# A change to a kernel

A Trainium2 kernel in raw Bass. Each change is traced through the code before it is run; then its result is given, and at the end why.

## The inputs

From the reference program:

~~~python
kernel_name = 'mk_xattn_ffn_d2_seqx_r4_b40b0f'
~~~

The reference program's inputs, by name, type and shape:

~~~text
x: float32 [2, 1024, 256]
ctx_1024: float32 [2, 77, 256]
mask_BxS2_bf1: bool [2, 77]
L0_xattn_Wq: float32 [256, 256]
L0_xattn_bq: float32 [256]
L0_xattn_Wk: float32 [256, 256]
L0_xattn_bk: float32 [256]
L0_xattn_Wv: float32 [256, 256]
L0_xattn_bv: float32 [256]
L0_xattn_Wo: float32 [256, 256]
L0_xattn_bo: float32 [256]
L0_xattn_rk_table: float32 [257, 16]
L0_xattn_rv_table: float32 [257, 16]
L0_ffn_router_weight: float32 [8, 256]
L0_ffn_router_bias: float32 [8]
L0_ffn_gate_up_proj: float32 [8, 256, 1024]
L0_ffn_gate_up_bias: float32 [8, 1024]
L0_ffn_down_proj: float32 [8, 512, 256]
L0_ffn_down_bias: float32 [8, 256]
L1_xattn_ln_x_g: float32 [256]
L1_xattn_ln_x_b: float32 [256]
L1_xattn_ln_l_g: float32 [256]
L1_xattn_ln_l_b: float32 [256]
L1_xattn_qn_g: float32 [64]
L1_xattn_kn_g: float32 [64]
L1_xattn_Wq: float32 [256, 1024]
L1_xattn_Wkv: float32 [256, 2048]
L1_xattn_Wout: float32 [1024, 256]
L1_xattn_bout: float32 [256]
L1_ffn_Wg: float32 [256, 8]
L1_ffn_W1: float32 [8, 256, 1024]
L1_ffn_b1: float32 [8, 1024]
L1_ffn_W2: float32 [8, 1024, 256]
L1_ffn_b2: float32 [8, 256]
~~~

## The kernel

This version passes the check below. Parts that the changes do not touch are left out, as marked.

~~~python
from contextlib import ExitStack, contextmanager
import concourse.bass as bass
from concourse import mybir
import numpy as np
F32 = mybir.dt.float32
F32R = mybir.dt.float32r
BF16 = mybir.dt.bfloat16
I32 = mybir.dt.int32
U32 = mybir.dt.uint32
U8 = mybir.dt.uint8
ALU = mybir.AluOpType
ACT = mybir.ActivationFunctionType
AX = mybir.AxisListType
P = 128
BATCH, SEQ, E = 2, 1024, 256
CTX = 77
TOKENS = BATCH * SEQ
TILES = TOKENS // P
EC = E // P
# ... lines 20 to 22 left out
REACH = 128
GROUP = P // D0
HEAD_GROUPS = H0 // GROUP
BAND = CTX + P - 1
V0 = D0 + 1
NEAR = 2
BANK = 512
NE = 8
TOPK = 2
SLOT_COLS = TOPK * TILES
BLOCKS = TOPK * TOKENS // P + NE
DUMP = TOPK * TOKENS
H1, D1 = 16, 64
KEYS = SEQ + CTX
KT_TILES = SEQ // P + 1
PAIRS = H1 // 2
# ... lines 39 to 45 left out
        self.engine, self.sem, self.n = engine, sem, 0
# ... lines 47 to 52 left out
def layer_norm(nc, name, src, dst, ident, dstT=None, gain=None, shift=None, store=None):
    with phase(nc) as ctx:
        sb = lambda n, s, d=F32: ctx.enter_context(nc.sbuf_tensor(f"{name}_{n}", s, d))
        sem = lambda n: nc.alloc_semaphore(f"{name}_{n}")
# ... lines 57 to 61 left out
        turned = [ctx.enter_context(nc.psum_tensor(f"{name}_turned{i}", [P, EC, P], F32)) for i in range(4)]
# ... lines 63 to 95 left out
        def _(act):
            for t in range(TILES if dstT is not None else 0):
# ... lines 98 to 101 left out
                else:
                    for c in range(EC):
                        ins = nc.scalar.activation(dstT[:, c, cols], turned[t % 4][:, c, :], ACT.Identity,
                                                   bias=shift[:, c:c + 1], scale=gain[:, c:c + 1])
# ... lines 106 to 130 left out
def layer0_attention(nc, I, xres, ident):
    with phase(nc) as ctx:
        sb = lambda n, s, d=F32: ctx.enter_context(nc.sbuf_tensor(f"a0_{n}", s, d))
        sem = lambda n: nc.alloc_semaphore(f"a0_{n}")
# ... lines 135 to 147 left out
        with ExitStack() as c2:
            sb2 = lambda n, s, d=F32: c2.enter_context(nc.sbuf_tensor(f"a0p_{n}", s, d))
# ... lines 150 to 153 left out
            W = {n: sb2(n, [P, EC, E]) for n in ("Wq", "Wk", "Wv")}
            ctxT = sb2("ctxT", [P, EC, BATCH * CTX])
# ... lines 156 to 167 left out
            step, bias_ready, tails = sem2("step"), sem2("bias_ready"), sem2("tails")
# ... lines 169 to 211 left out
                            ins = nc.tensor.matmul(pq[i % 4][:, :], W["Wq"][:, c, g * P:(g + 1) * P],
                                                   xnT[:, c, n * BANK:(n + 1) * BANK], start=c == 0, stop=c == EC - 1)
                        ins.then_inc(q_done, 1)
            @block.scalar
            def _(act):
# ... lines 217 to 221 left out
                for g in range(EC):
                    for n in range(TOKENS // BANK):
                        i = g * (TOKENS // BANK) + n
                        act.wait_ge(q_done, i + 1)
                        nc.scalar.activation(QT[:, g, n * BANK:(n + 1) * BANK], pq[i % 4][:, :], ACT.Identity,
                                             bias=bqs[:, g:g + 1], scale=D0 ** -0.5).then_inc(q_out, 1)
# ... lines 228 to 258 left out
        GB = GROUP // 2
        SB = H0 // GB
# ... lines 261 to 266 left out
        peak = sb("peak", [P, 2, H0])
        prob = sb("prob", [P, 3, CTX, H0])
        near_prob = sb("near_prob", [P, NN, CTX, H0])
        band_prob = sb("band_prob", [P, 2, BAND, H0])
        probT = sb("probT", [P, 2, GROUP, P])
        rsum = sb("rsum", [P, H0])
        O = sb("O", [P, H0, D0])
        OT = sb("OT", [P, EC, P])
        yb = sb("yb", [P, E])
        ps = ctx.enter_context(nc.psum_tensor("a0_ps", [P, SB, BANK], F32))
        pt = ctx.enter_context(nc.psum_tensor("a0_pt", [P, GROUP, P], F32))
        po = ctx.enter_context(nc.psum_tensor("a0_po", [P, H0, V0], F32))
        py = ctx.enter_context(nc.psum_tensor("a0_py", [P, BANK], F32))
# ... lines 280 to 284 left out
        o_out, ot_done, ot_out, y_done, y_out = (sem(n) for n in ("o_out", "ot_done", "ot_out", "y_done", "y_out"))
        step = sem("step")
# ... lines 287 to 295 left out
        ahead = [range(until[i - 1] if i else 1, until[i]) for i in range(TILES)]
# ... lines 297 to 323 left out
        def _(pe):
# ... lines 325 to 346 left out
            for i, t in enumerate(value_order):
# ... lines 348 to 351 left out
                for r, blocks in enumerate(rounds(t)):
# ... lines 353 to 356 left out
                    for j, (h, c) in enumerate(blocks):
                        if c is None:
                            ins = nc.tensor.transpose(pt[0:CTX, j, :], prob_of(t)[:, :, h], ident[:, :])
                        else:
                            rows = slice(c * (BAND // 2), (c + 1) * (BAND // 2))
# ... lines 362 to 368 left out
                    for j, (h, c) in enumerate(blocks):
                        rhs = vones[:, far, b, h, :] if c is None else rv[:, near_tiles.index(t) % NEAR, c, :]
                        rows = CTX if c is None else BAND // 2
# ... lines 372 to 386 left out
        def _(act):
# ... lines 388 to 403 left out
            for i, t in enumerate(value_order):
                for j in ahead[i]:
                    soft(j)
                for r, blocks in enumerate(rounds(t)):
# ... lines 408 to 410 left out
                    rows = CTX if blocks[0][1] is None else BAND // 2
# ... lines 412 to 416 left out
        def _(dve):
            s = Steps(dve, step)
            def shift(i):
                t = soft_order[i]
                dve.wait_ge(s_done, i + 1)
                src = ps[:, :, 0:GB * CTX].rearrange("p b (h k) -> p b h k", h=GB)
                if t in near_tiles:
# ... lines 424 to 429 left out
                    src = biased[:, :, :].rearrange("p (b h) k -> p b h k", b=SB)
# ... lines 431 to 452 left out
def route(nc, name, I, layer, xnT, lists):
    with phase(nc) as ctx:
        sb = lambda n, s, d=F32: ctx.enter_context(nc.sbuf_tensor(f"{name}_{n}", s, d))
        sem = lambda n: nc.alloc_semaphore(f"{name}_{n}")
# ... lines 457 to 460 left out
        before = sb("before", [P, P])
# ... lines 462 to 471 left out
        first = sb("first", [P, TILES])
# ... lines 473 to 481 left out
        part = sb("part", [P, 2, SLOT_COLS], I32)
# ... lines 483 to 497 left out
        loaded, step, shifted, exps = sem("loaded"), sem("step"), sem("shifted"), sem("exps")
# ... lines 499 to 533 left out
        def _(dve):
# ... lines 535 to 573 left out
            src, k = 0, 1
            while k < SLOT_COLS:
# ... lines 576 to 578 left out
                src, k = 1 - src, 2 * k
# ... lines 580 to 585 left out
            src, k = 0, 1
            while k < NE:
# ... lines 588 to 590 left out
                src, k = 1 - src, 2 * k
# ... lines 592 to 627 left out
def experts(nc, name, layer, ident, lists, xn_rows, y_rows, up, down, bup, bdown, weights_ready, ff):
# ... lines 629 to 633 left out
    with phase(nc) as ctx:
        sb = lambda n, s, d=F32: ctx.enter_context(nc.sbuf_tensor(f"{name}_{n}", s, d))
        sem = lambda n: nc.alloc_semaphore(f"{name}_{n}")
        ps = lambda n, s: ctx.enter_context(nc.psum_tensor(f"{name}_{n}", s, F32))
# ... lines 638 to 647 left out
        py = ps("py", [P, BANK])
# ... lines 649 to 652 left out
        step, gate_ready, sig_ready = sem("step"), sem("gate_ready"), sem("sig_ready")
        block = ctx.enter_context(nc.Block())
        def steps(engine, body):
# ... lines 656 to 721 left out
        def _(act):
# ... lines 723 to 727 left out
            def body(s, q, first, last):
# ... lines 729 to 736 left out
                if not isinstance(s, int) or s < BLOCKS:
# ... lines 738 to 740 left out
                    else:
# ... lines 742 to 744 left out
                        nc.scalar.activation(sig[:, :], h[:, q, 0:ff], ACT.Sigmoid, scale=1.702).then_inc(sig_ready, 1)
            steps(act, body)
        @block.vector
        def _(dve):
            v = nc.vector
            dve.wait_ge(weights_ready[0], weights_ready[1])
            def body(s, q, first, last):
# ... lines 752 to 768 left out
                if layer == 0 and (not isinstance(s, int) or s < BLOCKS):
# ... lines 770 to 772 left out
                    v.tensor_tensor(a[:, q, :], h[:, q, 0:ff], sig[:, :], ALU.mult).then_inc(step, 1)
                    dve.wait_ge(step, s * 2 + 2)
                    v.scalar_tensor_tensor(a[:, q, :], h[:, q, ff:], 1.0, a[:, q, :], ALU.add, ALU.mult).then_inc(a_done, 1)
            steps(dve, body)
def combine(nc, name, gates, y_rows, xres):
    with phase(nc) as ctx:
        got = [ctx.enter_context(nc.sbuf_tensor(f"{name}_got{i}", [P, TOPK, E], F32)) for i in range(4)]
        loaded = [nc.alloc_semaphore(f"{name}_loaded{i}") for i in range(4)]
        added, half = nc.alloc_semaphore(f"{name}_added"), nc.alloc_semaphore(f"{name}_half")
        rows = y_rows[0:DUMP, :].rearrange("(k t p) e -> t p k e", k=TOPK, p=P)
        block = ctx.enter_context(nc.Block())
        @block.sync
        def _(sp):
            for t in range(TILES):
                if t >= 4:
                    sp.wait_ge(added, t - 3)
                sp.dma_start(got[t % 4][:, :, :], rows[t]).then_inc(loaded[t % 4], 16)
        @block.vector
        def _(dve):
            for t in range(TILES):
                dve.wait_ge(loaded[t % 4], 16 * (t // 4 + 1))
                nc.vector.scalar_tensor_tensor(xres[:, t, :], got[t % 4][:, 0, :], gates[:, 0, t:t + 1], xres[:, t, :],
                                               ALU.mult, ALU.add).then_inc(half, 1)
                dve.wait_ge(half, t + 1)
                nc.vector.scalar_tensor_tensor(xres[:, t, :], got[t % 4][:, 1, :], gates[:, 1, t:t + 1], xres[:, t, :],
                                               ALU.mult, ALU.add).then_inc(added, 1)
def mixture(nc, I, xres, ident, layer):
# ... lines 800 to 806 left out
    y_rows = nc.dram_tensor(f"{name}_y_rows", [DUMP + BLOCKS * P, E], F32).ap()
    with phase(nc) as ctx:
        gates = ctx.enter_context(nc.sbuf_tensor(f"{name}_gates", [P, TOPK, TILES], F32))
        with ExitStack() as c2:
# ... lines 811 to 816 left out
            with nc.Block() as block:
                @block.sync
                def _(sp):
                    for e in range(NE):
                        sp.dma_start(up[:, e], I[wup][e].rearrange("(c p) n -> p c n", p=P)).then_inc(weights_loaded, 16)
                    sp.dma_start(bup[:, :, :].rearrange("p e n -> p (e n)"),
                                 I[wbup].to_broadcast([P, NE * E * 4])).then_inc(weights_loaded, 16)
                    sp.dma_start(bdown[:, :, :].rearrange("p e n -> p (e n)"),
                                 I[wbdown].to_broadcast([P, NE * E])).then_inc(weights_loaded, 16)
            with ExitStack() as c3:
                xn = c3.enter_context(nc.sbuf_tensor(f"{name}_xn", [P, TILES, E], F32))
                xnT = c3.enter_context(nc.sbuf_tensor(f"{name}_xnT", [P, EC, TOKENS], F32))
                layer_norm(nc, f"{name}ln", xres, xn, ident, xnT, store=xn_rows)
                route(nc, f"{name}r", I, layer, xnT, lists)
            down = sb("down", [P, NE, FC, E])
            with nc.Block() as block:
                @block.sync
                def _(sp):
                    for e in range(NE):
                        sp.dma_start(down[:, e], I[wdown][e].rearrange("(c p) n -> p c n", p=P)).then_inc(weights_loaded, 16)
            experts(nc, f"{name}e", layer, ident, lists, xn_rows, y_rows, up, down, bup, bdown,
                    (weights_loaded, 16 * (2 * NE + 2)), ff)
        combine(nc, f"{name}c", gates, y_rows, xres)
class Pair:
    def __init__(self, g, b, hp, parity):
        self.g, self.b, self.hp, self.parity = g, b, hp, parity
    def next(self):
# ... lines 844 to 870 stand in the diff
            for r in range(2):
                body(Pair(i * 2 + (b * PAIRS + r), b, i * 2 + r, r))
        for hp in (PAIRS - 2, PAIRS - 1):
            body(Pair(b * PAIRS + hp, b, hp, hp % 2))
def layer1_attention(nc, I, xres, ident):
    with phase(nc) as outer:
        o_rows = nc.dram_tensor("a1_o_rows", [TOKENS, H1 * D1], F32).ap()
        attn = outer.enter_context(ExitStack())
        sb = lambda n, s, d=F32: attn.enter_context(nc.sbuf_tensor(f"a1_{n}", s, d))
        sem = lambda n: nc.alloc_semaphore(f"a1_{n}")
        latT = sb("latT", [P, EC, TOKENS])
        ctxT = sb("ctxT", [P, EC, BATCH * CTX])
        Wq = sb("Wq", [P, EC, H1 * D1])
        Wkv = sb("Wkv", [P, EC, 2 * H1 * D1])
        valid = sb("valid", [CTX, BATCH])
        gamma = sb("gamma", [P, 1])
        with ExitStack() as c2:
            sb2 = lambda n, s, d=F32: c2.enter_context(nc.sbuf_tensor(f"a1n_{n}", s, d))
# ... lines 889 to 900 left out
            var, expo, rstd = sb2("var", [CTX, BATCH]), sb2("expo", [CTX, BATCH]), sb2("rstd", [CTX, BATCH])
            cn = sb2("cn", [CTX, BATCH, E])
            pc = c2.enter_context(nc.psum_tensor("a1_pc", [P, EC, BATCH, 128], F32))
            loaded, step, expo_set, var_done, rstd_done = (sem2(n) for n in ("loaded", "step", "expo_set", "var_done", "rstd_done"))
            cn_done, pc_done, ctxT_done, gamma_done = (sem2(n) for n in ("cn_done", "pc_done", "ctxT_done", "gamma_done"))
            with nc.Block() as block:
                @block.sync
                def _(sp):
                    for dst, src in ((lng, "ln_l_g"), (lnb, "ln_l_b"), (cng, "ln_x_g"), (cnb, "ln_x_b")):
                        sp.dma_start(dst[:, :], I[f"L1_xattn_{src}"]).then_inc(loaded, 16)
                    sp.dma_start(qg[:, :], I["L1_xattn_qn_g"]).then_inc(loaded, 16)
                    sp.dma_start(kg[:, :], I["L1_xattn_kn_g"]).then_inc(loaded, 16)
                    sp.dma_start(mask[:, :, :].rearrange("p b k -> p (b k)"),
                                 I["mask"].to_broadcast([P, BATCH * CTX])).then_inc(loaded, 16)
                    sp.dma_start(maskT[:, :], I["maskT"]).then_inc(loaded, 16)
                    sp.dma_start(c[:, :, :], I["ctx"].rearrange("b k e -> k b e")).then_inc(loaded, 16)
                    sp.dma_start(Wq[:, :, :], I["L1_xattn_Wq"].rearrange("(c p) n -> p c n", p=P)).then_inc(loaded, 16)
                    sp.dma_start(Wkv[:, :, :], I["L1_xattn_Wkv"].rearrange("(c p) n -> p c n", p=P)).then_inc(loaded, 16)
                    sp.wait_ge(loaded, 176)
                @block.gpsimd
                def _(pool):
# ... lines 922 to 924 left out
                    nc.gpsimd.tensor_tensor(rstd[:, :], var[:, :], expo[:, :], ALU.pow).then_inc(rstd_done, 1)
                @block.vector
                def _(dve):
# ... lines 928 to 938 left out
                    v.tensor_scalar(var[:, :], moments[:, :, 1], LN_EPS, None, ALU.add).then_inc(var_done, 1)
                    dve.wait_ge(rstd_done, 1)
                    for b in range(BATCH):
                        v.tensor_scalar(cn[:, b, :], c[:, b, :], moments[:, b, 0:1], rstd[:, b:b + 1],
                                        ALU.subtract, ALU.mult).then_inc(cn_done, 1)
                @block.tensor
                def _(pe):
                    pe.wait_ge(cn_done, BATCH)
                    for b in range(BATCH):
                        for e in range(EC):
                            ins = nc.tensor.transpose(pc[:, e, b, 0:CTX], cn[:, b, e * P:(e + 1) * P], ident[0:CTX, 0:CTX])
                    ins.then_inc(pc_done, 1)
                @block.scalar
                def _(act):
                    act.wait_ge(loaded, 176)
                    act.wait_ge(pc_done, 1)
                    for e in range(EC):
                        nc.scalar.activation(ctxT[:, e, :].rearrange("p (b k) -> p b k", b=BATCH), pc[:, e, :, 0:CTX],
                                             ACT.Identity, bias=cnb[:, e:e + 1], scale=cng[:, e:e + 1])
            layer_norm(nc, "a1lat", xres, lat, ident)
            layer_norm(nc, "a1ln", lat, lat2, ident, latT, gain=lng, shift=lnb)
            with nc.Block() as block:
                @block.vector
                def _(dve):
# ... lines 963 to 965 left out
                    for e in range(EC):
                        x = ctxT[:, e, :].rearrange("p (b k) -> p b k", b=BATCH)
                        y = stand_in[:, e, :].rearrange("p (b k) -> p b k", b=BATCH)
                        first = latT[:, e, :].rearrange("p (b s) -> p b s", b=BATCH)[:, :, 0:1].to_broadcast([P, BATCH, CTX])
                        s.mark(v.tensor_tensor(x, x, maskf[:, :, :], ALU.mult))
                        s.after(v.tensor_tensor(y, first, maskn[:, :, :], ALU.mult))
                        s.after(v.tensor_tensor(x, x, y, ALU.add))
        W2 = KEYS + 1
        S = SEQ // P
        KHL = sb("KHL", [P, 2, 2, 2, W2], F32R)
        QHL = sb("QHL", [P, 2, 2, SEQ], F32R)
        V1 = sb("V1", [P, 2, KT_TILES, 2, D1 + 1])
        knat, qnat = sb("knat", [P, KT_TILES, P]), sb("qnat", [P, S, P])
        ksq, qsq = sb("ksq", [P, KT_TILES, P]), sb("qsq", [P, S, P])
        kvar, qvar = sb("kvar", [P, KT_TILES * 2]), sb("qvar", [P, S * 2])
        kinv, qinv = sb("kinv", [P, KT_TILES * 2]), sb("qinv", [P, S * 2])
# ... lines 982 to 988 stand in the diff
        part_peak = sb("part_peak", [P, 2, 3])
# ... lines 990 to 996 stand in the diff
        khigh, qhigh, qlow, bank_filled, part_peaked, peaked = (
            sem(n) for n in ("khigh", "qhigh", "qlow", "bank_filled", "part_peaked", "peaked"))
        exped, turned, turned_act, turned_dve, weighed, rsum_done, o_out = (
            sem(n) for n in ("exped", "turned", "turned_act", "turned_dve", "weighed", "rsum_done", "o_out"))
        o_stored = [sem(f"o_stored{i}") for i in range(2)]
        NSET = 6
        block = attn.enter_context(nc.Block())
        @block.sync
        def _(sp):
            for i in range(2):
                sp.sem_inc(o_stored[i], 16)
            def body(pair):
                sp.wait_ge(o_out, pair.g * (UNITS // 2) + (UNITS // 2 + 2))
                rows = o_rows[pair.b * SEQ:(pair.b + 1) * SEQ, :].rearrange("(t p) n -> p t n", p=P)
                hp = pair.hp
                cols = bass.ds(hp * P, P)
                sp.dma_start(rows[:, :, cols], O[:, pair.parity, :, :]).then_inc(o_stored[pair.parity], 16)
            all_pairs(sp, body)
            for i in range(2):
                sp.wait_ge(o_stored[i], 16 * BATCH * PAIRS // 2 + 16)
        @block.gpsimd
        def _(pool):
            g_ = nc.gpsimd
            g_.memset(expo[:, :], -0.5).then_inc(set_up, 1)
            g_.memset(knat[:, KT_TILES - 1, :], 0.0).then_inc(set_up, 1)
            for p in range(2):
                for h in range(2):
                    g_.memset(V1[:, p, 0:S, h, D1:D1 + 1], 1.0).then_inc(set_up, 1)
# ... lines 1025 to 1042 stand in the diff
                        for d in range(2):
                            ins = g_.tensor_tensor(dup[:, :, h, d, :], src, scale, ALU.mult)
                    ins.then_inc(scaled, 1)
            body(Pair(0, 0, 0, 0), True)
# ... lines 1047 to 1188 stand in the diff
            v = nc.vector
            dve.sem_inc(o_out, 2)
            for p in range(2):
                for h in range(2):
                    for part in range(2):
# ... lines 1194 to 1224 stand in the diff
                n = pair.g * 2 + (j + 1)
                dve.wait_ge(squared, n)
# ... lines 1227 to 1264 stand in the diff
            sb3 = lambda n, s, d=F32: c3.enter_context(nc.sbuf_tensor(f"a1o_{n}", s, d))
            sem3 = lambda n: nc.alloc_semaphore(f"a1o_{n}")
            OC = H1 * D1 // P
            Wout, bout = sb3("Wout", [P, OC, E]), sb3("bout", [P, E])
            o = sb3("o", [P, 4, H1 * D1])
            oT = sb3("oT", [P, 2, OC, P])
            yb = sb3("yb", [P, 2, E])
            pT = [c3.enter_context(nc.psum_tensor(f"a1o_pT{i}", [P, OC, P], F32)) for i in range(2)]
            py = [c3.enter_context(nc.psum_tensor(f"a1o_py{i}", [P, BANK], F32)) for i in range(2)]
            w_loaded, t_done, t_out, y_done, y_out, added = (sem3(n) for n in ("w_loaded", "t_done", "t_out", "y_done", "y_out", "added"))
            o_loaded = [sem3(f"o_loaded{i}") for i in range(4)]
            with nc.Block() as block:
                @block.sync
                def _(sp):
                    sp.dma_start(Wout[:, :, :], I["L1_xattn_Wout"].rearrange("(c p) n -> p c n", p=P)).then_inc(w_loaded, 16)
                    sp.dma_start(bout[:, :], I["L1_xattn_bout"].to_broadcast([P, E])).then_inc(w_loaded, 16)
                    for t in range(TILES):
# ... lines 1282 to 1285 left out
                def _(pe):
                    def project(t):
                        pe.wait_ge(t_out, t + 1)
                        if t >= 2:
                            pe.wait_ge(y_out, t - 1)
                        for c in range(OC):
                            ins = nc.tensor.matmul(py[t % 2][:, 0:E], oT[:, t % 2, c, :], Wout[:, c, :],
                                                   start=c == 0, stop=c == OC - 1)
                        ins.then_inc(y_done, 1)
                    pe.wait_ge(w_loaded, 32)
                    for t in range(TILES):
# ... lines 1297 to 1299 left out
                        for c in range(OC):
                            ins = nc.tensor.transpose(pT[t % 2][:, c, :], o[:, t % 4, c * P:(c + 1) * P], ident[:, :])
# ... lines 1302 to 1306 left out
                def _(act):
                    for t in range(TILES):
# ... lines 1309 to 1311 left out
                        nc.scalar.activation(oT[:, t % 2, :, :], pT[t % 2][:, :, :], ACT.Copy).then_inc(t_out, 1)
# ... lines 1313 to 1328 left out
def lay_out(inputs):
# ... lines 1330 to 1339 left out
    rows = np.clip(np.arange(BAND)[None, :] - (P - 1) - P * np.arange(NEAR)[:, None], -REACH, REACH) + REACH
# ... lines 1341 to 1364 left out
def program(nc, I, out):
    with ExitStack() as ctx:
        xres = ctx.enter_context(nc.sbuf_tensor("xres", [P, TILES, E], F32))
        ident = ctx.enter_context(nc.sbuf_tensor("ident", [P, P], F32))
# ... lines 1369 to 1383 left out
~~~

## The check

Each version is built for the chip and then run in the instruction-level simulator with its race detector on. The run must end, and the outputs must be finite and agree with the reference within bounds. A version can fail by a data race, a semaphore race, a deadlock, NaN or inf, wrong values, a read of memory that it has not written, or a refusal by the build. The simulator fills memory that was never written with NaN and refuses most reads of bytes that still belong to an earlier tile.

## Change 1, to the kernel above

~~~diff
--- before.py
+++ after.py
@@ -844,27 +844,16 @@
         if isinstance(self.g, int):
             return Pair(self.g + 1, *divmod(self.g + 1, PAIRS), 1 - self.parity) if self.g + 1 < BATCH * PAIRS else None
         return Pair(self.g + 1, self.b, self.hp + 1, 1 - self.parity)
-PREPARE = ["K", "Q", "V", "K0", "K1", "Q0", "Q1"]
-ORDER = ["K", 0, 1, "Q", 2, 3, "V", 4, 5, 6, 7, "K0", 8, 9, "K1", 10, 11, "Q0", 12, "Q1", 13, 14, 15]
 UNITS = 2 * (SEQ // P)
-BY_ACT, BY_DVE = ("K", "Q", "V"), ("K0", "K1", "Q0", "Q1")
-def order(pair):
-    last = isinstance(pair.g, int) and pair.g == BATCH * PAIRS - 1
-    return [t for t in ORDER if isinstance(t, int)] if last else ORDER
-def ahead(pair, k, by):
-    k += by
-    if k >= len(order(pair)):
-        k -= len(order(pair))
-        pair = pair.next()
-        if pair is None:
-            return None
-    step = order(pair)[k]
-    return pair if isinstance(step, int) else pair.next(), step, (len(PREPARE) + pair.parity * len(ORDER) + k) % 2
-def prepared(pair, step):
-    return pair.g * len(PREPARE) + (PREPARE.index(step) + 1)
-def freed(pair, step):
-    by = BY_DVE if step in BY_DVE else BY_ACT
-    return pair.g * len(by) + (by.index(step) + 1)
+PIECES = ["Ka", "Kb", "c", "Qa", "Qb", "Va", "K0a", "K0b", "Kc", "K1a", "K1b", "Q0a", "Q1a", "Q0b", "Q1b", "Vb"]
+PROJECTED = ["Ka", "Kb", "c", "Qa", "Qb", "Va", "Vb"]
+KEY_TURNS = ["K0a", "K0b", "Kc", "K1a", "K1b"]
+QUERY_TURNS = ["Q0a", "Q1a", "Q0b", "Q1b"]
+TURNS = KEY_TURNS + QUERY_TURNS
+def count(pair, step, steps):
+    return pair.g * len(steps) + (steps.index(step) + 1)
+def ahead(pair, u, by):
+    return (pair, u + by) if u + by < UNITS else (pair.next(), u + by - UNITS)
 def all_pairs(engine, body):
     for b in range(BATCH):
         with engine.Fori(0, PAIRS // 2 - 1) as i:
@@ -982,7 +971,7 @@
         expo = sb("expo", [P, KT_TILES * 2])
         kdup = sb("kdup", [P, KT_TILES, 2, 2, D1])
         qdup = sb("qdup", [P, S, 2, 2, D1])
-        qgam = sb("qgam", [P, SEQ])
+        qgam = sb("qgam", [P, BANK])
         npeak = sb("npeak", [P, 2])
         prob = sb("prob", [P, 2, KEYS])
         probT = sb("probT", [P, 2, KT_TILES, P])
@@ -990,7 +979,8 @@
         rsum = sb("rsum", [P, 2, 2])
         O = sb("O", [P, 2, S, P])
         slot = [attn.enter_context(nc.psum_tensor(f"a1_slot{i}", [P, 3 * BANK], F32)) for i in range(2)]
-        po = [attn.enter_context(nc.psum_tensor(f"a1_po{i}", [P, 2, D1 + 1], F32)) for i in range(2)]
+        side = attn.enter_context(nc.psum_tensor("a1_side", [P, BANK], F32))
+        po = attn.enter_context(nc.psum_tensor("a1_po", [P, 2, 2, D1 + 1], F32))
         filled, act_freed, dve_freed = sem("filled"), sem("act_freed"), sem("dve_freed")
         set_up, padded, squared, meaned, powered, scaled, summed = (
             sem(n) for n in ("set_up", "padded", "squared", "meaned", "powered", "scaled", "summed"))
@@ -1025,18 +1015,18 @@
             pool.wait_ge(set_up, NSET)
             def body(pair, first):
                 n = pair.g
-                for nat, sq, step in ((knat, ksq, "K"), (qnat, qsq, "Q")):
-                    pool.wait_ge(act_freed, freed(pair, step))
+                for nat, sq, step in ((knat, ksq, "c"), (qnat, qsq, "Qb")):
+                    pool.wait_ge(act_freed, count(pair, step, PROJECTED))
                     if not first:
                         pool.wait_ge(meaned, n * 2)
                     g_.tensor_tensor(sq[:, :, :], nat[:, :, :], nat[:, :, :], ALU.mult).then_inc(squared, 1)
-                for j, (nat, dup, var, inv, last) in enumerate(((knat, kdup, kvar, kinv, "K1"), (qnat, qdup, qvar, qinv, "Q1"))):
+                for j, (nat, dup, var, inv, last) in enumerate(((knat, kdup, kvar, kinv, "K1b"), (qnat, qdup, qvar, qinv, "Q1b"))):
                     tiles = nat.shape[1]
                     pool.wait_ge(meaned, n * 2 + (j + 1))
                     g_.tensor_tensor(inv[:, :], var[:, :], expo[:, 0:2 * tiles], ALU.pow).then_inc(powered, 1)
                     pool.wait_ge(powered, n * 2 + (j + 1))
                     if not first:
-                        pool.wait_ge(filled, prepared(Pair(pair.g - 1, 0, 0, 0), last))
+                        pool.wait_ge(filled, count(Pair(pair.g - 1, 0, 0, 0), last, PIECES))
                     for h in range(2):
                         src = nat[:, :, h * D1:(h + 1) * D1]
                         scale = inv[:, :].rearrange("p (t h) -> p t h", h=2)[:, :, h:h + 1].to_broadcast([P, tiles, D1])
@@ -1047,142 +1037,154 @@
             body(Pair(1, 0, 0, 0), False)
             with pool.Fori(2, BATCH * PAIRS) as g:
                 body(Pair(g, 0, 0, 0), False)
+        HALF = S // 2
         @block.tensor
         def _(pe):
             t_ = nc.tensor
-            def await_read(pair, step):
-                if isinstance(step, int):
-                    n = pair.g * UNITS + (step + 1)
-                    pe.wait_ge(turned_act, n)
-                    pe.wait_ge(turned_dve, n)
+            def project(out, x, W, hp):
+                for c in range(EC):
+                    ins = t_.matmul(out, x[:, c, :], W[:, c, bass.ds(hp, P)], start=c == 0, stop=c == EC - 1)
+                return ins
+            def piece(pair, step):
+                k = PIECES.index(step)
+                if k or not (isinstance(pair.g, int) and pair.g == 0):
+                    before = PIECES[k - 1]
+                    owner = pair if k else Pair(pair.g - 1, 0, 0, 0)
+                    if before in PROJECTED:
+                        pe.wait_ge(act_freed, count(owner, before, PROJECTED))
+                    else:
+                        pe.wait_ge(dve_freed, count(owner, before, TURNS))
+                b, hp = pair.b, pair.hp
+                ctx = ctxT[:, :, b * CTX:(b + 1) * CTX]
+                lo = HALF if step.endswith("b") else 0
+                if step == "c":
+                    project(side[0:CTX, 0:P], ctx, Wkv, hp * P)
+                    ins = project(side[0:CTX, P:2 * P], ctx, Wkv, hp * P + H1 * D1)
+                elif step in PROJECTED:
+                    W, off = {"K": (Wkv, 0), "V": (Wkv, H1 * D1), "Q": (Wq, 0)}[step[0]]
+                    for j in range(HALF):
+                        t = b * S + lo + j
+                        ins = project(side[:, j * P:(j + 1) * P], latT[:, :, t * P:(t + 1) * P], W, hp * P + off)
                 else:
-                    pe.wait_ge(dve_freed if step in BY_DVE else act_freed, freed(pair, step))
-            def fill(pair, step, sl):
-                out = slot[sl]
-                b = pair.b
-                if step in BY_ACT:
-                    W, off = {"K": (Wkv, 0), "V": (Wkv, H1 * D1), "Q": (Wq, 0)}[step]
-                    hp = pair.hp
-                    for j in range(S if step == "Q" else KT_TILES):
-                        lhs = latT[:, :, b * SEQ + j * P:b * SEQ + (j + 1) * P] if j < S else ctxT[:, :, b * CTX:(b + 1) * CTX]
-                        for c in range(EC):
-                            ins = t_.matmul(out[0:P if j < S else CTX, j * P:(j + 1) * P], lhs[:, c, :],
-                                            W[:, c, bass.ds(hp * P + off, P)], start=c == 0, stop=c == EC - 1)
-                    ins.then_inc(filled, 1)
-                elif step in BY_DVE:
-                    h = int(step[1])
                     pe.wait_ge(scaled, pair.g * 2 + (1 if step[0] == "K" else 2))
                     dup = kdup if step[0] == "K" else qdup
-                    for j in range(S):
-                        ins = t_.transpose(out[:, j * P:(j + 1) * P], dup[:, j, h, :, :].rearrange("p a d -> p (a d)"), ident[:, :])
-                    if step[0] == "K":
-                        ins = t_.transpose(out[:, SEQ:KEYS], dup[0:CTX, S, h, :, :].rearrange("p a d -> p (a d)"),
-                                           ident[0:CTX, 0:CTX])
-                    ins.then_inc(filled, 1)
-                else:
-                    t, h = divmod(step, 2)
-                    if step == 0:
-                        pe.wait_ge(dve_freed, freed(pair, "K1"))
-                        pe.wait_ge(qlow, pair.g * 2 + 2)
-                    q = QHL[:, pair.parity, h, t * P:(t + 1) * P]
-                    for lo, hi in ((0, BANK), (BANK, SEQ), (SEQ, W2)):
-                        for part in range(2):
-                            ins = t_.matmul(out[:, lo:hi], q, KHL[:, pair.parity, h, part, lo:hi],
-                                            start=part == 0, stop=part == 1)
-                        ins.then_inc(bank_filled, 1)
-            def turn(pair, u, sl):
+                    if step == "Kc":
+                        for h in range(2):
+                            ins = t_.transpose(side[:, h * CTX:(h + 1) * CTX], dup[0:CTX, S, h, :, :].rearrange("p a d -> p (a d)"),
+                                               ident[0:CTX, 0:CTX])
+                    else:
+                        h = int(step[1])
+                        for j in range(HALF):
+                            ins = t_.transpose(side[:, j * P:(j + 1) * P], dup[:, lo + j, h, :, :].rearrange("p a d -> p (a d)"),
+                                               ident[:, :])
+                ins.then_inc(filled, 1)
+            def score(pair, u):
+                out = slot[u % 2]
+                t, h = divmod(u, 2)
+                if u == 0:
+                    pe.wait_ge(dve_freed, count(pair, "K1b", TURNS))
+                if u in (0, 1, 2 * HALF, 2 * HALF + 1):
+                    pe.wait_ge(qlow, count(pair, QUERY_TURNS[u % 2 + (2 if u >= 2 * HALF else 0)], QUERY_TURNS))
+                q = QHL[:, pair.parity, h, t * P:(t + 1) * P]
+                for lo, hi in ((0, BANK), (BANK, SEQ), (SEQ, W2)):
+                    for part in range(2):
+                        ins = t_.matmul(out[:, lo:hi], q, KHL[:, pair.parity, h, part, lo:hi],
+                                        start=part == 0, stop=part == 1)
+                    ins.then_inc(bank_filled, 1)
+            def turn(pair, u):
+                out = slot[u % 2]
                 pe.wait_ge(exped, pair.g * UNITS + (u + 1))
                 for j in range(S):
-                    ins = t_.transpose(slot[sl][:, j * P:(j + 1) * P], prob[:, u % 2, j * P:(j + 1) * P], ident[:, :])
+                    ins = t_.transpose(out[:, j * P:(j + 1) * P], prob[:, u % 2, j * P:(j + 1) * P], ident[:, :])
                     if j == BANK // P - 1:
                         ins.then_inc(turned, 1)
-                t_.transpose(slot[sl][0:CTX, SEQ:SEQ + P], prob[:, u % 2, SEQ:KEYS], ident[:, :]).then_inc(turned, 1)
+                t_.transpose(out[0:CTX, SEQ:SEQ + P], prob[:, u % 2, SEQ:KEYS], ident[:, :]).then_inc(turned, 1)
+            def await_copies(pair, u):
+                pe.wait_ge(turned_act, pair.g * UNITS + (u + 1))
+                pe.wait_ge(turned_dve, pair.g * UNITS + (u + 1))
             def weigh(pair, u):
-                n = pair.g * UNITS + (u + 1)
                 t, h = divmod(u, 2)
-                pe.wait_ge(turned_act, n)
-                pe.wait_ge(turned_dve, n)
+                if u == 0:
+                    pe.wait_ge(act_freed, count(pair, "Vb", PROJECTED))
+                await_copies(pair, u)
                 if h == 0:
                     pe.wait_ge(o_out, pair.g * S + (t + 1))
                 for j in range(KT_TILES):
                     rows = P if j < S else CTX
-                    ins = t_.matmul(po[t % 2][:, h, :], probT[0:rows, u % 2, j, :], V1[0:rows, pair.parity, j, h, :],
+                    ins = t_.matmul(po[:, t % 2, h, :], probT[0:rows, u % 2, j, :], V1[0:rows, pair.parity, j, h, :],
                                     start=j == 0, stop=j == S)
                 ins.then_inc(weighed, 1)
             start = Pair(0, 0, 0, 0)
+            for step in PIECES:
+                piece(start, step)
             pe.wait_ge(padded, 10)
-            for k, step in enumerate(PREPARE):
-                if k >= 2:
-                    await_read(start, PREPARE[k - 2])
-                fill(start, step, k % 2)
-            for k in range(2):
-                await_read(start, PREPARE[k - 2])
-                fill(*ahead(start, 0, k))
+            score(start, 0)
+            score(start, 1)
             def body(pair):
-                for k, step in enumerate(order(pair)):
-                    if isinstance(step, int):
-                        turn(pair, step, ahead(pair, k, 0)[2])
-                        if step > 0:
-                            weigh(pair, step - 1)
-                    if ahead(pair, k, 2):
-                        await_read(*ahead(pair, k, 0)[0:2])
-                        fill(*ahead(pair, k, 2))
-                    if step == UNITS - 1:
-                        weigh(pair, step)
+                after = pair.next()
+                for u in range(UNITS):
+                    turn(pair, u)
+                    if after:
+                        piece(after, PIECES[u])
+                    if u > 0:
+                        weigh(pair, u - 1)
+                    nxt = ahead(pair, u, 2)
+                    if nxt[0]:
+                        await_copies(pair, u)
+                        score(*nxt)
+                weigh(pair, UNITS - 1)
             all_pairs(pe, body)
         @block.scalar
         def _(act):
             a_ = nc.scalar
-            def read(pair, step, sl):
-                act.wait_ge(filled, prepared(pair, step))
-                src = slot[sl]
+            def piece(pair, step):
+                if step in QUERY_TURNS:
+                    return
+                act.wait_ge(filled, count(pair, step, PIECES))
                 first = isinstance(pair.g, int) and pair.g == 0
-                if step in BY_ACT:
-                    tiles = S if step == "Q" else KT_TILES
-                    view = src[:, 0:tiles * P].rearrange("p (t h d) -> p t h d", h=2, d=D1)
-                    if step == "V":
-                        V = V1[:, pair.parity]
-                        ok = valid[:, pair.b:pair.b + 1]
-                        if first:
-                            act.wait_ge(set_up, NSET)
-                        a_.activation(V[:, 0:S, :, 0:D1], view[:, 0:S], ACT.Copy)
-                        a_.activation(V[0:CTX, S, :, D1], ok.to_broadcast([CTX, 2]), ACT.Copy)
-                        a_.activation(V[0:CTX, S, :, 0:D1], view[0:CTX, S], ACT.Identity, scale=ok).then_inc(act_freed, 1)
-                        return
-                    nat = knat if step == "K" else qnat
+                lo = HALF if step.endswith("b") else 0
+                half = side[:, :].rearrange("p (t h d) -> p t h d", h=2, d=D1)
+                V = V1[:, pair.parity]
+                K = knat[:, :, :].rearrange("p t (h d) -> p t h d", h=2)
+                Q = qnat[:, :, :].rearrange("p t (h d) -> p t h d", h=2)
+                if step in ("Ka", "Qa"):
                     if first:
                         act.wait_ge(set_up, NSET)
                     else:
-                        act.wait_ge(scaled, pair.g * 2 - (1 if step == "K" else 0))
-                    nat = nat[:, :, :].rearrange("p t (h d) -> p t h d", h=2)
-                    ins = a_.activation(nat[:, 0:S], view[:, 0:S], ACT.Copy)
-                    if tiles > S:
-                        ins = a_.activation(nat[0:CTX, S], view[0:CTX, S], ACT.Copy)
-                    ins.then_inc(act_freed, 1)
-                elif step in ("K0", "K1"):
-                    a_.activation(KHL[:, pair.parity, int(step[1]), 0, 0:KEYS], src[:, 0:KEYS], ACT.Copy).then_inc(khigh, 1)
-            def exponentials(pair, u, sl):
+                        act.wait_ge(scaled, pair.g * 2 - (1 if step == "Ka" else 0))
+                if step == "c":
+                    ok = valid[:, pair.b:pair.b + 1]
+                    a_.activation(K[0:CTX, S], half[0:CTX, 0], ACT.Copy)
+                    a_.activation(V[0:CTX, S, :, D1], ok.to_broadcast([CTX, 2]), ACT.Copy)
+                    a_.activation(V[0:CTX, S, :, 0:D1], half[0:CTX, 1], ACT.Identity, scale=ok).then_inc(act_freed, 1)
+                elif step in PROJECTED:
+                    dst = {"K": K, "Q": Q}[step[0]][:, lo:lo + HALF] if step[0] != "V" else V[:, lo:lo + HALF, :, 0:D1]
+                    a_.activation(dst, half, ACT.Copy).then_inc(act_freed, 1)
+                elif step == "Kc":
+                    a_.activation(KHL[:, pair.parity, :, 0, SEQ:KEYS], side[:, 0:2 * CTX].rearrange("p (h k) -> p h k", h=2),
+                                  ACT.Copy).then_inc(khigh, 1)
+                else:
+                    a_.activation(KHL[:, pair.parity, int(step[1]), 0, lo * P:lo * P + BANK], side[:, :], ACT.Copy).then_inc(khigh, 1)
+            def exponentials(pair, u):
                 act.wait_ge(peaked, pair.g * UNITS + (u + 1))
-                a_.activation(prob[:, u % 2, :], slot[sl][:, 0:KEYS], ACT.Exp, bias=npeak[:, u % 2:u % 2 + 1]).then_inc(exped, 1)
-            def copy(pair, u, sl):
+                a_.activation(prob[:, u % 2, :], slot[u % 2][:, 0:KEYS], ACT.Exp, bias=npeak[:, u % 2:u % 2 + 1]).then_inc(exped, 1)
+            def copy(pair, u):
                 act.wait_ge(turned, (pair.g * UNITS + u) * 2 + 1)
-                a_.activation(probT[:, u % 2, 0:BANK // P, :], slot[sl][:, 0:BANK].rearrange("p (t q) -> p t q", q=P),
+                a_.activation(probT[:, u % 2, 0:BANK // P, :], slot[u % 2][:, 0:BANK].rearrange("p (t q) -> p t q", q=P),
                               ACT.Copy).then_inc(turned_act, 1)
             start = Pair(0, 0, 0, 0)
-            for k, step in enumerate(PREPARE):
-                read(start, step, k % 2)
-            assert ORDER[0] == "K" and ORDER[1] == 0
-            read(*ahead(start, 0, 0))
+            for step in PIECES:
+                piece(start, step)
+            exponentials(start, 0)
             def body(pair):
-                for k, step in enumerate(order(pair)):
-                    if isinstance(step, int):
-                        copy(*ahead(pair, k, 0))
-                    nxt = ahead(pair, k, 1)
-                    if nxt and isinstance(nxt[1], int):
+                after = pair.next()
+                for u in range(UNITS):
+                    copy(pair, u)
+                    nxt = ahead(pair, u, 1)
+                    if nxt[0]:
                         exponentials(*nxt)
-                    nxt = ahead(pair, k, 2)
-                    if nxt and not isinstance(nxt[1], int):
-                        read(*nxt)
+                    if after:
+                        piece(after, PIECES[u])
             all_pairs(act, body)
         @block.vector
         def _(dve):
@@ -1194,31 +1196,34 @@
                         v.memset(KHL[:, p, h, part, KEYS:W2].bitcast(F32), 0.0).then_inc(padded, 1)
             for i in range(2):
                 v.memset(slot[i][:, 2 * BANK:], 0.0).then_inc(padded, 1)
-            def read(pair, step, sl):
-                src = slot[sl]
-                if isinstance(step, int):
-                    n = (pair.g * UNITS + step) * 3
-                    part = part_peak[:, step % 2, :]
-                    for i, (lo, hi) in enumerate(((0, BANK), (BANK, SEQ), (SEQ, KEYS))):
-                        dve.wait_ge(bank_filled, n + (i + 1))
-                        v.tensor_reduce(part[:, i:i + 1], src[:, lo:hi], AX.X, ALU.max).then_inc(part_peaked, 1)
-                    dve.wait_ge(part_peaked, n + 3)
-                    v.tensor_reduce(npeak[:, step % 2:step % 2 + 1], part, AX.X, ALU.max, negate=True).then_inc(peaked, 1)
-                elif step in ("K0", "K1"):
-                    h = int(step[1])
-                    dve.wait_ge(khigh, pair.g * 2 + (h + 1))
-                    k = KHL[:, pair.parity, h]
-                    v.tensor_tensor(k[:, 1, 0:KEYS], src[:, 0:KEYS], k[:, 0, 0:KEYS], ALU.subtract).then_inc(dve_freed, 1)
-                elif step in ("Q0", "Q1"):
-                    h = int(step[1])
-                    q = QHL[:, pair.parity, h]
-                    dve.wait_ge(filled, prepared(pair, step))
-                    if h or not (isinstance(pair.g, int) and pair.g == 0):
-                        dve.wait_ge(qlow, pair.g * 2 + h)
-                    v.tensor_scalar(qgam[:, :], src[:, 0:SEQ], gamma[:, 0:1], None, ALU.mult).then_inc(dve_freed, 1)
-                    dve.wait_ge(dve_freed, freed(pair, step))
-                    v.tensor_copy(q[:, :], qgam[:, :]).then_inc(qhigh, 1)
-                    dve.wait_ge(qhigh, pair.g * 2 + (h + 1))
+            def peak(pair, u):
+                n = (pair.g * UNITS + u) * 3
+                part = part_peak[:, u % 2, :]
+                for i, (lo, hi) in enumerate(((0, BANK), (BANK, SEQ), (SEQ, KEYS))):
+                    dve.wait_ge(bank_filled, n + (i + 1))
+                    v.tensor_reduce(part[:, i:i + 1], slot[u % 2][:, lo:hi], AX.X, ALU.max).then_inc(part_peaked, 1)
+                dve.wait_ge(part_peaked, n + 3)
+                v.tensor_reduce(npeak[:, u % 2:u % 2 + 1], part, AX.X, ALU.max, negate=True).then_inc(peaked, 1)
+            def piece(pair, step):
+                lo = BANK if step.endswith("b") else 0
+                if step in KEY_TURNS:
+                    dve.wait_ge(khigh, count(pair, step, KEY_TURNS))
+                    if step == "Kc":
+                        K, src = KHL[:, pair.parity, :, :, SEQ:KEYS], side[:, 0:2 * CTX].rearrange("p (h k) -> p h k", h=2)
+                        v.tensor_tensor(K[:, :, 1], src, K[:, :, 0], ALU.subtract).then_inc(dve_freed, 1)
+                    else:
+                        K = KHL[:, pair.parity, int(step[1]), :, lo:lo + BANK]
+                        v.tensor_tensor(K[:, 1], side[:, :], K[:, 0], ALU.subtract).then_inc(dve_freed, 1)
+                elif step in QUERY_TURNS:
+                    n = count(pair, step, QUERY_TURNS)
+                    q = QHL[:, pair.parity, int(step[1]), lo:lo + BANK]
+                    dve.wait_ge(filled, count(pair, step, PIECES))
+                    if step != QUERY_TURNS[0] or not (isinstance(pair.g, int) and pair.g == 0):
+                        dve.wait_ge(qlow, n - 1)
+                    v.tensor_scalar(qgam[:, :], side[:, :], gamma[:, 0:1], None, ALU.mult).then_inc(dve_freed, 1)
+                    dve.wait_ge(dve_freed, count(pair, step, TURNS))
+                    v.tensor_copy(q, qgam[:, :]).then_inc(qhigh, 1)
+                    dve.wait_ge(qhigh, n)
                     v.tensor_tensor(q[D1:, :], qgam[D1:, :], q[D1:, :], ALU.subtract).then_inc(qlow, 1)
             def sums(pair, j):
                 sq, var = ((ksq, kvar), (qsq, qvar))[j]
@@ -1227,38 +1232,40 @@
                 v.tensor_reduce(var[:, :], sq[:, :, :].rearrange("p t (h d) -> p (t h) d", h=2), AX.X, ALU.add).then_inc(summed, 1)
                 dve.wait_ge(summed, n)
                 v.tensor_scalar(var[:, :], var[:, :], 1.0 / D1, 1e-16, ALU.mult, ALU.max).then_inc(meaned, 1)
-            def copy(pair, u, sl):
+            def copy(pair, u):
                 dve.wait_ge(turned, (pair.g * UNITS + u) * 2 + 2)
-                v.tensor_copy(probT[:, u % 2, BANK // P:, :], slot[sl][:, BANK:SEQ + P].rearrange("p (t q) -> p t q", q=P)
+                v.tensor_copy(probT[:, u % 2, BANK // P:, :], slot[u % 2][:, BANK:SEQ + P].rearrange("p (t q) -> p t q", q=P)
                               ).then_inc(turned_dve, 1)
             def normalise(pair, t):
+                out = po[:, t % 2]
                 dve.wait_ge(weighed, pair.g * UNITS + (2 * t + 2))
-                v.reciprocal(rsum[:, t % 2, :], po[t % 2][:, :, D1]).then_inc(rsum_done, 1)
+                v.reciprocal(rsum[:, t % 2, :], out[:, :, D1]).then_inc(rsum_done, 1)
                 dve.wait_ge(rsum_done, pair.g * S + (t + 1))
                 if t == 0:
                     dve.wait_ge(o_stored[pair.parity], (pair.g - pair.parity) * 8 + 16)
-                v.tensor_tensor(O[:, pair.parity, t, :].rearrange("p (h d) -> p h d", h=2), po[t % 2][:, :, 0:D1],
+                v.tensor_tensor(O[:, pair.parity, t, :].rearrange("p (h d) -> p h d", h=2), out[:, :, 0:D1],
                                 rsum[:, t % 2, :].unsqueeze(2).to_broadcast([P, 2, D1]), ALU.mult).then_inc(o_out, 1)
             start = Pair(0, 0, 0, 0)
             sums(start, 0)
             sums(start, 1)
-            for k, step in enumerate(PREPARE):
-                read(start, step, k % 2)
-            for k in range(2):
-                read(*ahead(start, 0, k))
+            for step in PIECES:
+                piece(start, step)
+            peak(start, 0)
+            peak(start, 1)
             def body(pair):
                 after = pair.next()
-                for k, step in enumerate(order(pair)):
-                    if isinstance(step, int):
-                        copy(*ahead(pair, k, 0))
-                        if step and step % 2 == 0:
-                            normalise(pair, step // 2 - 1)
-                        if after and step in (2, 7):
-                            sums(after, int(step == 7))
-                    if ahead(pair, k, 2):
-                        read(*ahead(pair, k, 2))
-                    if step == UNITS - 1:
-                        normalise(pair, S - 1)
+                for u in range(UNITS):
+                    copy(pair, u)
+                    if u and u % 2 == 0:
+                        normalise(pair, u // 2 - 1)
+                    nxt = ahead(pair, u, 2)
+                    if nxt[0]:
+                        peak(*nxt)
+                    if after:
+                        piece(after, PIECES[u])
+                        if PIECES[u] in ("Qa", "Va"):
+                            sums(after, int(PIECES[u] == "Va"))
+                normalise(pair, S - 1)
             all_pairs(dve, body)
         attn.close()
         with ExitStack() as c3:
~~~

### Trace

1. The hunks, in order.
 - The step tables become `PIECES` (16), `PROJECTED` (7), `KEY_TURNS` (5), `QUERY_TURNS` (4) and `TURNS` (9), with `count` and a new `ahead`.
 - `qgam` shrinks from `[P, SEQ]` to `[P, BANK]`.
 - PSUM: a new `side` `[P, BANK]`; the two `po` tensors become one, `[P, 2, 2, D1 + 1]`.
 - gpsimd: its `act_freed` and `filled` targets change.
 - PE: `piece` fills `side`; `score` and `turn` use `slot[u % 2]`; `weigh` writes `po[:, t % 2, h, :]`.
 - ACT: `piece`, `exponentials`, `copy`.
 - DVE: `peak`, `piece`, `normalise`, and the `sums` placement.

2. PSUM space. Each slot is 3*512 fp32, or 3 banks, so two take 6. `side` is 2048 bytes, one bank. `po` is 2*2*65*4 = 1040 bytes, one bank. The total is 8 of 8, so it fits. SBUF only shrinks.

3. Counters. `act_freed` rises once per projected piece. ACT meets Ka, Kb, c, Qa, Qb, Va, Vb in that order, which is `PROJECTED`. `dve_freed` rises for K0a, K0b, Kc, K1a, K1b, Q0a, Q1a, Q0b, Q1b, which is `TURNS`. `filled` rises 16 per pair. For g=1, piece Ka waits for `act_freed` 0*7+7 = 7, the Vb of pair 0. gpsimd waits for `filled` 0*16+11 for K1b of pair 0, which is index 10 plus 1. The counts agree.

4. Does `side` get rewritten before its readers finish? After a projected piece PE waits for `act_freed`. After a turn it waits for `dve_freed`. For key turns DVE first waits for `khigh`, so ACT has read before DVE does. For query turns only DVE reads, and the `tensor_scalar` that carries `dve_freed` is its only read. The single `side` bank is serialized among all three engines.

5. Shapes. `half` is [P,4,2,64]. `half[0:CTX, 0]` is [77,2,64] and matches `K[0:CTX, S]`. For Kb, `lo`=4 selects tiles 4 to 7. Kc uses 154 columns as [P,2,77] against KHL columns 1024 to 1101. `q` is 512 wide, like `qgam`. Every PSUM reader is ACT or DVE. These operands are legal.

6. Does `prob` get overwritten early? `exponentials(u+1)` writes the half that `turn(u-1)` read. ACT's own `copy(u-1)` waited only for the first `turned` count. However, `peaked` for u+1 comes from DVE `peak(u+1)`, issued after DVE `copy(u-1)`, which waited for the second count. `probT`: `copy(u)` waits for `turn(u)`, which PE issues after `weigh(u-2)`, and the Trainium skill's TensorE page states that matmuls complete in program order. Both close.

7. Slots: `score(u+2)` rewrites `slot[u%2]` after `await_copies(pair, u)` has seen both copies. During `turn`, ACT reads bank 0 after four transposes while PE writes banks 1 and 2, so the banks are disjoint. `npeak[u%2]` is rewritten by `peak(u+2)`, which needs `score(u+2)`, which follows `turn(u)` and its `exped` wait. Closed.

8. Deadlock. At the start PE runs 16 pieces; ACT consumes the projected ones, and gpsimd and DVE `sums` feed `scaled`. In the body at u=3, DVE `sums(after, 0)` needs `squared`, which needs c, freed at ACT u=2. At u=5, `sums(after, 1)` needs Qb, freed at u=4. At u=14 `score(after, 0)` needs K1b (piece 10) and Q0a (piece 11). At u=8 of the next pair it needs Q0b, piece 13. `weigh(after, 0)` needs Vb, filled at PE u=15 ahead of `weigh(14)`. No cycle appears.

9. V1 and KHL by parity: pair g+1 rewrites what pair g-1 used. ACT waits for a `filled` from a piece that PE issued after pair g-1's last `weigh`, so ACT is ordered. DVE's KHL and QHL writes follow `peak` of the same old scores. Closed.

10. The merged `po`. `weigh` for h=0 waits `pe.wait_ge(o_out, pair.g * S + (t + 1))`, and DVE seeds `o_out` with 2. For g=0, t=1 the target is 2, already met by the seed, so no `normalise` is required. That was two-tile buffering over two tensors in two banks. Now tiles 0 and 1 lie at bytes 0 to 519 and 520 to 1039 of one bank. Does anything else order PE `weigh(2)` after DVE `normalise(0)`?

11. Tracing pair 0. DVE at u=2 runs `copy(2)`, `normalise(0)`, `peak(4)`. `normalise(0)` needs `weighed` 2, from `weigh(1)` at PE u=2. PE then does `await_copies(2)`, met by DVE `copy(2)` before `normalise(0)`; `score(4)`; `turn(3)`, which needs `exped` 4, from `peaked` 4, from `peak(3)` at DVE u=1; and piece Qa, which needs `act_freed` for c, an ACT event. Then comes `weigh(2)`. Every one of these waits can be met while DVE is still in `normalise(0)`. PE writes `po[:, 1, 0, :]` while `reciprocal` or `tensor_tensor` reads `po[:, 0]`: the same bank, the same partitions, unordered.

12. Later tiles. At t=3 the piece before PE's u=7 piece is K0a, a turn, whose `dve_freed` follows `normalise(2)`, so that case is ordered. At t=2 the preceding piece is Qb, projected, so the gap remains. In the last pair `after` is None and no piece wait exists, so every t from 1 to 7 is exposed. `weigh(2t+1)` is covered, because `turn(2t+2)` needs `peak(2t+2)`, which follows `normalise(t-1)`.

13. Do disjoint columns excuse this? The Trainium skill's PSUM page says no: a TensorE write and a VectorE read on one bank and quadrant collide even at other addresses, and it asks for semaphores by bank. Accumulation itself is sound: the h=0 group stops before h=1 starts, and first-matmul clearing touches bits and not data, so values would be right without a collision.

14. Weighing. Counters, shapes, space and liveness close. The one open place is the shared `po` bank, where `o_out` allows PE one tile ahead of the DVE read. In time, `normalise(0)` would usually finish while PE is on `score(4)` and `turn(3)`, so a detector that needs actual overlap could miss it. One that checks ordering meets it in pair 0. The forecast is an unordered PSUM bank conflict between `weigh` and `normalise`.

Verdict before the run: it fails with a data race (chance of passing: 30 in 100).

### Result

The version failed with a data race.

~~~text
PsumBankConflict: PSUM bank conflict (core 0): PE WRITE(a1_po) and the earlier DVE READ(a1_po) both use PSUM bank 7, partitions 0-31, and nothing orders them: the earlier instruction is DVE instruction #759 and engine PE is only synchronized with DVE instructions through #757.
Prior Instruction I-11358 : DVE TensorTensor wait:S[a1_o_stored0]>=R[DVE_tmp_11355] out=[dt.float32@a1_O_set:[[2048, 128], [1, 128]]] in=[dt.float32@a1_po_set:[[260, 128], [65, 2], [1, 64]], dt.float32@a1_rsum_set:[[4, 128], [1, 2], [0, 64]]] op=AluOpType.mult  update:S[a1_o_out]++1
Current Instruction I-5021 :  PE Matmult wait:S[a1_o_out]>=R[PE_tmp_5018] out=[dt.float32@a1_po_set+130:[[260, 128], [1, 65]]] in=[dt.float32@a1_V1_set:[[2340, 128], [1, 65]], dt.float32@a1_probT_set:[[2304, 128], [1, 128]]] start_tensor_calc=True stop_tensor_calc=False tile_size=(128, 128) tile_position=(0, 0) 
~~~

## Trying a fix

Steps 10 and 11 found this: the PE write at `a1_po_set+130` is `weigh(2)`, and DVE #759 is tile 0's multiply; PE knows DVE only through #757. The `o_out` target must cover `normalise(t - 1)`; all eight banks are taken, so the wait must grow by one.

~~~diff
--- before.py
+++ after.py
@@ -1109,5 +1109,5 @@
                 await_copies(pair, u)
                 if h == 0:
-                    pe.wait_ge(o_out, pair.g * S + (t + 1))
+                    pe.wait_ge(o_out, pair.g * S + (t + 2))
                 for j in range(KT_TILES):
                     rows = P if j < S else CTX
~~~

With the seed of 2, the new target counts every `normalise` before tile t, across pairs too, so bank 7 alternates between PE and DVE. The risk is deadlock: `normalise(t - 1)` needs only `weigh(2t - 1)` and older stores, both ahead of `weigh(2t)`. At g=0, t=0 the seed meets the target. The final pair follows the same order. A second fault hidden behind this one remains possible, but steps 3 to 9 found none. Chance of passing: 88 in 100.

The patched version passed the check.

The run confirms that the raised target orders the shared bank and that no second fault appears; the patched version was not run on a chip. The patch cures the fault and gives up the overlap of `weigh(2t)` with `normalise(t - 1)`. "must grow by one" is too strong: seeding `o_out` with 1, with the store target lowered to match, would also serve. "needs only": DVE also passes `copy(2t)` first, which needs `turn(2t)`.

## Why change 1 failed

The rule is in the message and on the Trainium skill's PSUM page: two engines on one bank and quadrant must be ordered, even at other addresses. Before the change, two `po` tensors, likely in separate banks, let a seed of 2 keep two tiles in flight.

A chip would be harmed if the accesses overlap: the page reports wrong reads and error 1004.

The trace in hindsight. Steps 10 and 11 decided it.

Step 8 slips: "At u=8 of the next pair it needs Q0b". `score` of unit 8 is issued at loop u=6, through `ahead(pair, u, 2)`.

Step 12 says `weigh(2t+1)` is covered "because `turn(2t+2)` needs `peak(2t+2)`". At t=7 that would be unit 16, and `UNITS` is 16, so it does not exist; `weigh(15)` is covered by `copy(15)`, which follows `normalise(6)`. Neither changes the finding.

The result settles step 14's doubt: the checker objects to missing order. The later exposed tiles of step 12 were not run to a report, but the patched version's target covers them too. No second fault was named.

To carry over. When PSUM tiles that were double-buffered in separate tensors are merged into one bank, check whether the semaphore seed and the wait's target still let TensorE start a tile before the other engine has read the previous one; disjoint columns do not protect it.
